# A change to a kernel

A Trainium2 kernel in raw Bass. Each change is traced through the code before it is run; then its result is given, and at the end why.

## The inputs

From the reference program:

~~~python
kernel_name = 'mk_xattn_ffn_d1_seqx_r4_0aba3b'
~~~

The reference program's inputs, by name, type and shape:

~~~text
x: float32 [32, 128, 256]
ctx_1024: float32 [32, 128, 256]
L0_xattn_Wq: float32 [256, 256]
L0_xattn_bq: float32 [256]
L0_xattn_Wk: float32 [256, 256]
L0_xattn_bk: float32 [256]
L0_xattn_Wv: float32 [256, 256]
L0_xattn_bv: float32 [256]
L0_xattn_Wd: float32 [256, 256]
L0_xattn_bd: float32 [256]
L0_ffn_w_red: float32 [256, 16]
L0_ffn_wg: float32 [8, 16]
L0_ffn_W1: float32 [8, 256, 512]
L0_ffn_b1: float32 [8, 512]
L0_ffn_W2: float32 [8, 512, 256]
L0_ffn_b2: float32 [8, 256]
~~~

## The kernel

This version passes the check below. Parts that the changes do not touch are left out, as marked.

~~~python
import concourse.bass as bass
from concourse import mybir
from contextlib import ExitStack
P = 128
C = 256
NH = 16
HD = C // NH
NT = 32
NTOK = NT * P
NE = 8
HID = 512
NG = 16
KC = C // P
KH = HID // P
NS = NT + NE - 1
NSP = NS + 1
ROW = 2 * C + 4
BW = 4 * C
EPS = 1e-5
HALF = NH // 2
W1W = KC * HID + KH
PVH = [(0, 5), (5, 9), (9, 13), (13, 16)]
PVD, PVG = range(len(PVH) - 1), len(PVH) - 1
class Tile:
    def __init__(self, unroll, i, c):
        self.unroll, self.i, self.c, self.par = unroll, i, c, c % 2
    def at(self, k=0):
        return self.c + k if self.i is None else self.i * self.unroll + (self.c + k)
    def slot(self, ring):
        return self.c % ring
    def turn(self, k=0, ring=2):
        n = self.c // ring + k
        return n if self.i is None else self.i * (self.unroll // ring) + n
def build(nc, x, ctx_in, Wq, bq, Wk, bk, Wv, bv, Wd, bd, w_red, wg, W1, b1, W2, b2, out):
    f32, bf16, i32 = mybir.dt.float32, mybir.dt.bfloat16, mybir.dt.int32
    ALU, ACT, AX = mybir.AluOpType, mybir.ActivationFunctionType, mybir.AxisListType.X
    attn_scr = nc.dram_tensor("attn_scr", [NT, NH, P, HD], f32, kind="Internal").ap()
    row_scr = nc.dram_tensor("row_scr", [NTOK, ROW], f32, kind="Internal").ap()
    bias_scr = nc.dram_tensor("bias_scr", [3, BW + NE * C], bf16, kind="Internal").ap()
    NB, B2O = BW + NE * C, BW
    es = ExitStack()
    with es:
        def sb(name, shape, dt=f32):
            return es.enter_context(nc.sbuf_tensor(name, shape, dt))
        sems = {}
        def sem(name):
            if name not in sems:
                sems[name] = es.enter_context(nc.semaphore(name))
            return sems[name]
        w1b = sb("w1b", [P, NE, W1W])
# ... lines 51 to 54 left out
        ones = sb("ones", [P, P], bf16)
        ident = sb("ident", [P, P])
        gate = sb("gate", [P, KC, NE])
        w1s = [sb(f"w1s{k}", [P, W1W]) for k in range(2)]
        half = sb("half", [P, 1])
        tri = sb("tri", [P, P], bf16)
        io_e = sb("io_e", [P, NT, NE])
        io_m = sb("io_m", [P, NE, NT])
        io_r = sb("io_r", [P, P])
        io_k = sb("io_k", [P, NSP])
        io_n = sb("io_n", [P, NT])
        pid = sb("pid", [P, 1])
        seg = sb("seg", [P, NE, NT])
        one8 = sb("one8", [P, NE])
        xt = [sb(f"xt{k}", [P, C]) for k in range(2)]
        ct = [sb(f"ct{k}", [P, C]) for k in range(2)]
        xr = [sb(f"xr{k}", [P, C]) for k in range(2)]
# ... lines 72 to 75 left out
        kk = [sb(f"kk{k}", [P, C]) for k in range(2)]
        prod = [sb(f"prod{k}", [P, HALF, C]) for k in range(2)]
# ... lines 78 to 87 left out
        cat = [sb(f"cat{k}", [P, ROW]) for k in range(2)]
# ... lines 89 to 98 left out
        def bank(name):
            return es.enter_context(nc.psum_tensor(name, [P, 512], f32))
        bT, bQ, bO, bA, bY, bG = (bank(n) for n in ("bT", "bQ", "bO", "bA", "bY", "bG"))
        bKV = [bank("bKV0"), bank("bKV1")]
        programs = {e: [] for e in ("sync", "gpsimd", "vector", "scalar", "tensor")}
        def on_engine(name):
            return programs[name].append
        def done(inst, ev, by=1):
            return inst.then_inc(sem(ev), by)
        def need(eng, ev, n):
            if not isinstance(n, int) or n > 0:
                eng.wait_ge(sem(ev), n)
        wst = [sb(f"wst{w}", [P, KC, C]) for w in range(4)]
        bcol = [C // P] * 4 + [NE * C // P]
        bst, bres, bres2 = (sb(n, [P, NB // P]) for n in ("bst", "bres", "bres2"))
        bsp = sb("bsp", [P, 3, NB // P], bf16)
        wrp = sb("wrp", [P, KC, P])
        wrT = sb("wrT", [P, KC, P])
        wgT = sb("wgT", [NG, NE])
        wgb = sb("wgb", [P, NE * NG])
        wgs = sb("wgs", [P, NE * NG])
        nrm, nr2, nr3, nr4 = (sb(n, [P, NE]) for n in ("nrm", "nr2", "nr3", "nr4"))
        b1s = sb("b1s", [NE * KH, P])
        BIASES = (bq, bk, bv, bd, b2.rearrange("e h -> (e h)"))
        bofs = [sum(bcol[:k]) for k in range(len(bcol))]
        @on_engine("sync")
        def _(eng):
            for w, src in enumerate((Wq, Wk, Wv, Wd)):
                done(eng.dma_start(wst[w][:, :, :], src.rearrange("(a p) c -> p a c", p=P)), f"ld_w{w}", 16)
            need(eng, "pad0", 1)
            done(eng.dma_start(wrp[:, :, 0:NG], w_red.rearrange("(a p) g -> p a g", p=P)), "ld_g", 16)
            done(eng.dma_start(wgb[:, :], wg.rearrange("e g -> (e g)").rearrange("(o n) -> o n", o=1)
                               .broadcast_to((P, NE * NG))), "ld_g", 16)
            with nc.allow_non_contiguous_dma("wg transposed, 128 elements"):
                done(eng.dma_start(wgT[:, :], wg.rearrange("e g -> g e")), "ld_g", 16)
            done(eng.dma_start(b1s[:, :], b1.rearrange("e (k p) -> (e k) p", p=P)), "ld_b1", 16)
        @on_engine("scalar")
        def _(eng):
            for src, o, n in zip(BIASES, bofs, bcol):
                done(eng.dma_start(bst[:, o:o + n], src.rearrange("(p f) -> p f", p=P)), "ld_b", 16)
            need(eng, "bsplit", 1)
            for o, n in zip(bofs, bcol):
                done(eng.dma_start(bias_scr[:, o * P:(o + n) * P].rearrange("k (p f) -> p k f", p=P),
                                   bsp[:, :, o:o + n]), "st_b", 16)
            need(eng, "st_b", 16 * len(bcol))
            need(eng, "const", 1)
            done(eng.dma_start(brow[0:3, :], bias_scr), "ld_br", 16)
            need(eng, "nrm", 1)
            done(eng.activation(nr2[:, :], nrm[:, :], ACT.Sqrt), "nsq")
        @on_engine("gpsimd")
        def _(eng):
            done(eng.memset(wrp[:, :, :], 0.0), "pad0")
            eng.memset(ident[:, :], 0.0)
            eng.memset(tri[:, :], 1.0)
            eng.memset(seg[:, :, :], 1.0)
            done(eng.memset(brow[:, :], 0.0), "filled")
            need(eng, "filled", 1)
            done(eng.affine_select(out=ident[:, :], in_=ident[:, :], compare_op=ALU.not_equal, fill=1.0,
                                   base=0, pattern=[[-1, P]], channel_multiplier=1), "ident")
            eng.affine_select(out=tri[:, :], in_=tri[:, :], compare_op=ALU.is_gt, fill=0.0, base=0,
                              pattern=[[1, P]], channel_multiplier=-1)
            eng.memset(seg[:, :, 0:1], 0.0)
            eng.memset(ones[:, :], 1.0)
            eng.memset(one8[:, :], 1.0)
            for t, pattern, base, per in ((io_e[:, :, :], [[0, NT], [-1, NE]], NE, 0),
                                          (io_m[:, :, :], [[0, NE], [P, NT]], 0, 0),
                                          (io_r[:, :], [[1, P]], 0, 0), (io_k[:, :], [[1, NSP]], 0, 0),
                                          (io_n[:, :], [[1, NT]], 0, 0), (pid[:, :], [[0, 1]], 0, 1)):
                eng.iota(t, pattern, base=base, channel_multiplier=per, allow_small_or_imprecise_dtypes=True)
            done(eng.memset(half[:, :], -0.5), "const")
        @on_engine("vector")
        def _(eng):
            need(eng, "ld_b", 16 * len(bcol))
            done(eng.tensor_copy(bsp[:, 0, :], bst[:, :]), "bpart")
            need(eng, "bpart", 1)
            done(eng.tensor_tensor(bres[:, :], bst[:, :], bsp[:, 0, :], ALU.subtract), "bpart")
            need(eng, "bpart", 2)
            done(eng.tensor_copy(bsp[:, 1, :], bres[:, :]), "bpart")
            need(eng, "bpart", 3)
            done(eng.tensor_tensor(bres2[:, :], bres[:, :], bsp[:, 1, :], ALU.subtract), "bpart")
            need(eng, "bpart", 4)
            done(eng.tensor_copy(bsp[:, 2, :], bres2[:, :]), "bsplit")
            for w in range(4):
                need(eng, "wtr", w + 1)
                done(eng.tensor_copy(wT[:, :, w * C:(w + 1) * C],
                                     wbank[w][:, :].rearrange("p (a c) -> p a c", a=KC)), "wT")
            need(eng, "ld_g", 48)
            done(eng.tensor_tensor(wgs[:, :], wgb[:, :], wgb[:, :], ALU.mult), "gsq")
            need(eng, "gsq", 1)
            done(eng.tensor_reduce(nrm[:, :], wgs[:, :].rearrange("p (e g) -> p e g", e=NE), AX, ALU.add), "nrm")
            need(eng, "wrt", 1)
            done(eng.tensor_copy(wrT[:, :, :], bY[:, 0:C].rearrange("p (a c) -> p a c", a=KC)), "wrTs")
            done(eng.tensor_copy(w1b[:, :, KC * HID:], bY[:, C:C + NE * KH].rearrange("p (e k) -> p e k", e=NE)),
                 "b1T")
            need(eng, "nsq", 1)
            done(eng.tensor_scalar(nr3[:, :], nr2[:, :], 1e-4, None, ALU.max), "nmax")
            need(eng, "nmax", 1)
            done(eng.reciprocal(nr4[:, :], nr3[:, :]), "ninv")
            need(eng, "ninv", 1)
            need(eng, "gmm", 1)
            done(eng.tensor_tensor(gate[:, :, :], bG[:, 0:KC * NE].rearrange("p (a e) -> p a e", a=KC),
                                   nr4[:, :].unsqueeze(1).broadcast_to((P, KC, NE)), ALU.mult), "gate")
            for k in range(2):
                done(eng.memset(cat[k][:, 2 * C:ROW], 0.0), "cat0")
        wbank = (bO, bKV[0], bKV[1], bA)
        @on_engine("tensor")
        def _(eng):
            need(eng, "ident", 1)
            for w in range(4):
                need(eng, f"ld_w{w}", 16)
                for a in range(KC):
                    for c in range(KC):
                        i_ = eng.transpose(wbank[w][:, c * C + a * P:c * C + (a + 1) * P],
                                           wst[w][:, a, c * P:(c + 1) * P], ident[:, :])
                done(i_, "wtr")
            need(eng, "ld_g", 48)
            for a in range(KC):
                eng.transpose(bY[:, a * P:(a + 1) * P], wrp[:, a, :], ident[:, :])
            need(eng, "ld_b1", 16)
            done(eng.transpose(bY[:, C:C + NE * KH], b1s[:, :], ident[0:NE * KH, 0:NE * KH]), "wrt")
            need(eng, "wrTs", 1)
            for a in range(KC):
                i_ = eng.matmul(bG[:, a * NE:(a + 1) * NE], wrT[0:NG, a, :], wgT[:, :], start=True, stop=True)
            done(i_, "gmm")
            need(eng, "wT", 4)
            need(eng, "b1T", 1)
            need(eng, "ld_br", 16)
            need(eng, "gate", 1)
            need(eng, "const", 1)
        LAGS, FIRST = 6, 8
        def steps(eng, body, total, first, lags, unroll=2, lead=0):
            def step(i, c):
                def on(lag):
                    n = Tile(unroll, i, c - lag)
                    return n if i is not None or 0 <= c - lag < total else None
                body(on)
            last = first + (total - lead - first) // unroll * unroll
            for c in range(first):
                step(None, c)
            with eng.Fori(0, (last - first) // unroll) as i:
                for u in range(unroll):
                    step(i, first + u)
            for c in range(last, total + lags):
                step(None, c)
        @on_engine("sync")
        def _(eng):
            def experts(e):
                done(eng.dma_start(w1b[:, e, 0:KC * HID].rearrange("p (k h) -> p k h", k=KC),
                                   W1[e].rearrange("(k p) h -> p k h", p=P)), "ld_moe", 16)
                done(eng.dma_start(w2[:, e * KH * C:(e + 1) * KH * C].rearrange("p (k c) -> p k c", k=KH),
                                   W2[e].rearrange("(k p) c -> p k c", p=P)), "ld_moe", 16)
            def body(on):
                nxt, a, e, c, g = on(-1), on(0), on(3), on(4), on(6)
                if g:
                    need(eng, "score", g.at(1))
                    done(eng.dma_start(row_scr[bass.ds(g.at() * P, P), :], cat[g.par][:, :]),
                         f"st_r{g.par}", 16)
                if nxt:
                    need(eng, "xn", nxt.at(-1))
                    done(eng.dma_start(xt[nxt.par][:, :], x[nxt.at()]), f"ld_x{nxt.par}", 16)
                    need(eng, "tr_c", nxt.at(-1))
                    done(eng.dma_start(ct[nxt.par][:, :], ctx_in[nxt.at()]), f"ld_c{nxt.par}", 16)
                if a and a.i is None and 0 <= a.c < NE:
                    experts(a.c)
                if c:
                    need(eng, "x2", c.at(-1))
                    done(eng.dma_start(xr[c.par][:, :], x[c.at()]), f"ld_xr{c.par}", 16)
                if e:
                    need(eng, "onorm", e.at(1))
                    done(eng.dma_start(attn_scr[e.at()].rearrange("i t d -> t i d"), ao[e.par][:, :, :]),
                         f"st_a{e.par}", 16)
                    need(eng, f"st_a{e.par}", e.turn(1) * 16)
                    need(eng, "tr_a", e.at(-1))
                    done(eng.dma_start(ar[e.par][:, :], attn_scr[e.at()]
                                       .rearrange("i (a b) d -> (i a) (b d)", b=NH)), f"ld_a{e.par}", 16)
            body(lambda lag: Tile(2, None, 0) if lag == -1 else None)
            steps(eng, body, NT, FIRST, LAGS, lead=1)
            for k in range(2):
                need(eng, f"st_r{k}", NT // 2 * 16)
        def pv_mult(eng, b, g):
            lo, hi = PVH[g]
            need(eng, f"pvm{g}", b.at(0))
            done(eng.tensor_tensor(
                pv[g][:, :, :].rearrange("p j (i d) -> p j i d", i=NH),
                vs[b.par][:, lo * HD:hi * HD].rearrange("p (j d) -> p j d", d=HD)
                .unsqueeze(2).broadcast_to((P, hi - lo, NH, HD)),
                pr[:, :, lo:hi].rearrange("p i j -> p j i")
                .unsqueeze(3).broadcast_to((P, hi - lo, NH, HD)), ALU.mult), f"pv{g}")
        @on_engine("gpsimd")
        def _(eng):
            def power(n, w):
                if n:
                    need(eng, f"ve{w}", n.at(1))
                    need(eng, "xn" if w == 0 else "x2n", n.at(0))
                    done(eng.tensor_tensor(rs[w][:, :], ve[w][:, :], half[:, :], ALU.pow), f"rs{w}")
                    need(eng, f"rs{w}", n.at(1))
                    done(eng.tensor_tensor(nb[w][:, :], nm[w][:, :], rs[w][:, :], ALU.mult), f"nb{w}")
            def products(n, h):
                if n:
                    if h == 0:
                        need(eng, "kcp", n.at(1))
                    need(eng, f"qkred{h}", n.at(0))
                    done(eng.tensor_tensor(
                        prod[h][:, :, :].rearrange("p i (j d) -> p i j d", j=NH),
                        q[n.par][:, h * HALF * HD:(h + 1) * HALF * HD].rearrange("p (i d) -> p i d", d=HD)
                        .unsqueeze(2).broadcast_to((P, HALF, NH, HD)),
                        kk[n.par][:, :].rearrange("p (j d) -> p j d", d=HD)
                        .unsqueeze(1).broadcast_to((P, HALF, NH, HD)), ALU.mult), f"qk{h}")
            def body(on):
                power(on(5), 1)
                power(on(0), 0)
                products(on(1), 0)
                b = on(2)
                if b:
                    need(eng, "vcp", b.at(1))
                    need(eng, "exp", b.at(1))
                    pv_mult(eng, b, PVG)
                products(on(1), 1)
            steps(eng, body, NT, FIRST, LAGS)
        @on_engine("vector")
        def _(eng):
            def body(on):
                a, b, e, c, d = (on(k) for k in (0, 2, 3, 4, 5))
                def qk_sum(h):
                    need(eng, f"qk{h}", b.at(1))
                    done(eng.tensor_reduce(lg[:, h * HALF:(h + 1) * HALF, :],
                                           prod[h][:, :, :].rearrange("p i (j d) -> p i j d", j=NH),
                                           AX, ALU.add), f"qkred{h}")
# ... lines 327 to 337 left out
                    qk_sum(0)
                if a:
                    moments(a, 0)
                if b:
                    qk_sum(1)
                    need(eng, "qkred1", b.at(1))
                    done(eng.tensor_reduce(mx[:, :], lg[:, :, :], AX, ALU.max), "mx")
                    need(eng, "mx", b.at(1))
                    done(eng.tensor_tensor(lg[:, :, :], lg[:, :, :],
                                           mx[:, :].unsqueeze(2).broadcast_to((P, NH, NH)),
                                           ALU.subtract), "lsub")
                if c:
                    need(eng, f"ld_xr{c.par}", c.turn(1) * 16)
                    need(eng, "wd", c.at(1))
                    need(eng, f"st_r{c.par}", c.turn(0) * 16)
                    done(eng.tensor_tensor(cat[c.par][:, C:2 * C], bY[:, 0:C], xr[c.par][:, :], ALU.add), "x2")
                if e:
                    need(eng, f"pvm{PVD[-1]}", e.at(1))
                    need(eng, f"st_a{e.par}", e.turn(0) * 16)
                    need(eng, "rsm", e.at(1))
                    done(eng.tensor_tensor(ao[e.par][:, :, :], bO[:, 0:C].rearrange("p (i d) -> p i d", i=NH),
                                           rsm[:, :].unsqueeze(2).broadcast_to((P, NH, HD)), ALU.mult), "onorm")
                if c:
                    need(eng, "x2", c.at(1))
                    done(eng.bn_stats(st[1][:, :], cat[c.par][:, C:2 * C]), "st1")
                    need(eng, "st1", c.at(1))
# ... lines 364 to 386 left out
        def _(eng):
            def normed(n, w, out_, in_, ev):
                need(eng, f"nb{w}", n.at(1))
                done(eng.activation(out_, in_, ACT.Identity, bias=nb[w][:, :], scale=rs[w][:, :]), ev)
            def body(on):
                a, v, b, c, d = (on(k) for k in (0, 1, 2, 4, 5))
                if d:
# ... lines 394 to 429 left out
                    need(eng, "gsub", d.at(1))
                    done(eng.activation(ge[:, :], glog[:, d.at(), :], ACT.Exp, accum_out=gs[:, :]), "gexp")
            steps(eng, body, NT, FIRST, LAGS)
        @on_engine("tensor")
        def _(eng):
            def bias(dst, off, n):
                return eng.matmul(dst, ones[:, :], brow[:, off:off + n], start=True, stop=False)
            def body(on):
# ... lines 438 to 459 left out
                if d:
                    need(eng, "x2n", d.at(1))
                    need(eng, "gsub", d.at(0))
                    for k in range(KC):
                        i_ = eng.transpose(bG[:, k * P:(k + 1) * P], cat[d.par][:, k * P:(k + 1) * P],
                                           ident[:, :])
                    done(i_, "tr_g")
# ... lines 467 to 484 left out
                    done(i_, "glg")
                if a:
                    need(eng, "qcp", a.at(0))
                    bias(bQ[:, 0:C], 0, C)
                    need(eng, "vcp", a.at(-1))
                    need(eng, "kcp", a.at(-1))
                    bias(bKV[a.par][:, :], C, 2 * C)
# ... lines 492 to 496 left out
                        i_ = eng.matmul(bKV[a.par][:, :], xcT[:, KC + k, :], wT[:, k, C:3 * C],
                                        start=False, stop=(k == KC - 1))
                    done(i_, "kv")
                if b:
                    need(eng, "onorm", b.at(0))
                    for g in (0, PVG, 1, 2):
                        pv_sum(g)
            steps(eng, body, NT, FIRST, LAGS)
        def fl(t):
            return t[:, :, :].rearrange("p a b -> p (a b)")
        r0, r1 = fl(prod[0]), fl(prod[1])
        oh = sb("oh", [P, NT, NE], bf16)
        idg = sb("idg", [P, NSP], i32)
        ids = sb("ids", [P, NSP], i32)
        texp = sb("texp", [P, NSP], i32)
        key = r0[:, 1024:1280].rearrange("p (n e) -> p n e", e=NE)
        top = r0[:, 1280:1280 + NT]
        tot = r0[:, 1312:1568].rearrange("p (e n) -> p e n", e=NE)
        inc = r0[:, 1568:1824].rearrange("p (e n) -> p e n", e=NE)
        til = r0[:, 1824:1824 + NE]
        tinc = r0[:, 1840:1840 + NE]
        texc = r0[:, 1856:1856 + NE]
        gtm = r1[:, 0:256].rearrange("p (e m) -> p e m", e=NE)
        exc = r1[:, 256:512].rearrange("p (e n) -> p e n", e=NE)
        slot = r1[:, 512:768].rearrange("p (n e) -> p n e", e=NE)
        pos = r1[:, 768:800]
        posr = r1[:, 800:832]
        posk = r1[:, 832:864]
        pint = r1[:, 864:896].bitcast(i32)
        pir = r1[:, 896:928].bitcast(i32)
        pik = r1[:, 928:960].bitcast(i32)
# ... lines 528 to 531 left out
        emp = r1[:, 1400:1400 + NSP]
        inv2 = r1[:, 1440:1440 + NSP]
        selr = [pv[k][:, 0:4, :].rearrange("p a b -> p (a b)").bitcast(bf16)
                .rearrange("p (n r) -> p n r", r=P) for k in range(2)]
        selk = [t.bitcast(bf16)[:, 0:16 * 3 * NSP].rearrange("p (n w k) -> p n w k", w=3, k=NSP)
                for t in (fl(pv[2]), w1s[0][:, 0:KC * HID])]
        @on_engine("vector")
        def _(eng):
            steps_ = [0]
            def then(i_):
                steps_[0] += 1
                done(i_, "rv")
                need(eng, "rv", steps_[0])
# ... lines 545 to 548 left out
            done(eng.tensor_tensor(oh[:, :, :], key, top.unsqueeze(2).broadcast_to((P, NT, NE)),
                                   ALU.is_equal), "oh")
            need(eng, "cnt", 1)
            then(eng.tensor_copy(tot, bT[:, 0:NT * NE].rearrange("p (n e) -> p e n", e=NE)))
            then(eng.tensor_tensor_scan(inc.rearrange("p e n -> p (e n)"), seg[:, :, :].rearrange("p e n -> p (e n)"),
                                        tot.rearrange("p e n -> p (e n)"), 0.0, ALU.mult, ALU.add))
            then(eng.tensor_tensor(gtm, inc[:, :, NT - 1:NT].broadcast_to((P, NE, NT)), io_m[:, :, :], ALU.is_gt))
            then(eng.tensor_reduce(til, gtm, AX, ALU.add))
            then(eng.tensor_tensor_scan(tinc, one8[:, :], til, 0.0, ALU.mult, ALU.add))
            then(eng.tensor_tensor(tcmp, tinc.unsqueeze(1).broadcast_to((P, NSP, NE)),
                                   io_k[:, :].unsqueeze(2).broadcast_to((P, NSP, NE)), ALU.is_le))
            then(eng.tensor_reduce(tsum, tcmp, AX, ALU.add))
            then(eng.tensor_scalar(tmin, tsum, float(NE - 1), None, ALU.min))
            done(eng.tensor_copy(texp[:, :], tmin), "texp")
            then(eng.tensor_tensor(texc, tinc, til, ALU.subtract))
            then(eng.tensor_tensor(exc, inc, tot, ALU.subtract))
            then(eng.scalar_tensor_tensor(inc, texc.unsqueeze(2).broadcast_to((P, NE, NT)), float(P), exc,
                                          ALU.mult, ALU.add))
            then(eng.tensor_tensor(slot, bQ[:, 0:NT * NE].rearrange("p (n e) -> p n e", e=NE),
                                   inc.rearrange("p e n -> p n e"), ALU.add))
            then(eng.tensor_tensor(slot, slot, oh[:, :, :], ALU.mult))
            then(eng.tensor_reduce(pos, slot, AX, ALU.add))
            then(eng.tensor_copy(pint, pos))
            then(eng.tensor_scalar(pir, pint, P - 1, None, ALU.bitwise_and))
            then(eng.tensor_scalar(pik, pint, P.bit_length() - 1, None, ALU.logical_shift_right))
            then(eng.tensor_copy(posr, pir))
            then(eng.tensor_copy(posk, pik))
            for k in range(2):
                n = slice(k * 16, k * 16 + 16)
                done(eng.tensor_tensor(selr[k], io_r[:, :].unsqueeze(1).broadcast_to((P, 16, P)),
                                       posr[:, n].unsqueeze(2).broadcast_to((P, 16, P)), ALU.is_equal), "selr")
                then(eng.tensor_tensor(selk[k][:, :, 0, :], io_k[:, :].unsqueeze(1).broadcast_to((P, 16, NSP)),
                                       posk[:, n].unsqueeze(2).broadcast_to((P, 16, NSP)), ALU.is_equal))
                done(eng.tensor_scalar(selk[k][:, :, 1, :], selk[k][:, :, 0, :], pid[:, :], None, ALU.mult), "selp")
                done(eng.tensor_tensor(selk[k][:, :, 2, :], selk[k][:, :, 0, :],
                                       io_n[:, n].unsqueeze(2).broadcast_to((P, 16, NSP)), ALU.mult), "selk")
            need(eng, "invmm", 1)
            then(eng.tensor_copy(inv2, bO[:, NSP:2 * NSP]))
            then(eng.scalar_tensor_tensor(inv, bO[:, 2 * NSP:3 * NSP], float(P), inv2, ALU.mult, ALU.add))
# ... lines 588 to 592 left out
        def _(eng):
            need(eng, "oh", 1)
            need(eng, "xcT", NT)
            need(eng, "qcp", NT)
            need(eng, "onorm", NT)
            ohf = oh[:, :, :].rearrange("p n e -> p (n e)")
            eng.matmul(bQ[:, 0:NT * NE], tri[:, :], ohf, start=True, stop=True)
            done(eng.matmul(bT[:, 0:NT * NE], ones[:, :], ohf, start=True, stop=True), "cnt")
            for n in range(NT):
                k = n // 16
                if n % 16 == 0:
                    need(eng, "selk", k + 1)
                i_ = eng.matmul(bO[:, 0:3 * NSP], selr[k][:, n % 16, :],
                                selk[k][:, n % 16, :, :].rearrange("p w k -> p (w k)"),
                                start=(n == 0), stop=(n == NT - 1))
            done(i_, "invmm")
        RB, FIRSTB, LAGSB = 4, 8, 4
# ... lines 610 to 618 left out
        def _(eng):
            def hold(k):
                eng.tensor_tensor(held[:, k:k + 1], half[:, :], half[:, :], ALU.add)
            need(eng, "inv", 2)
            for k in range(2):
                need(eng, f"st_r{k}", NT // 2 * 16)
            def body(on):
                a, c = on(0), on(4)
                if a:
# ... lines 628 to 690 left out
        def _(eng):
            def body(on):
                a = on(2)
                if a:
                    need(eng, "up", a.at(1))
                    need(eng, "down", a.at(-1))
                    for k in range(KH):
                        i_ = eng.activation(hT[a.par][:, k, :], bH[a.par][:, k * P:(k + 1) * P], ACT.Gelu,
                                            bias=w1s[a.par][:, KC * HID + k:KC * HID + k + 1])
                    done(i_, "gel")
            steps(eng, body, NS, FIRSTB, LAGSB, RB)
        @on_engine("vector")
        def _(eng):
            need(eng, "texp", 1)
            need(eng, "ld_moe", 16 * 2 * NE)
            def body(on):
                x_, b = on(1), on(3)
                if x_:
                    ex = eng.value_load(texp[0:1, bass.ds(x_.at(), 1)], min_val=0, max_val=NE - 1)
                    need(eng, "gel", x_.at(-1))
                    done(eng.tensor_scalar(w1s[x_.par][:, :], w1f[:, bass.ds(ex * W1W, W1W)], 1.0, None,
                                           ALU.mult), "w1s")
                    need(eng, "gtr", x_.at(1))
                    need(eng, "up", x_.at(-1))
                    done(eng.tensor_copy(gT[x_.par][:, :, :],
                                         bX[x_.par][:, 0:C].rearrange("p (a c) -> p a c", a=KC)), "gT")
                if b:
                    k = b.slot(RB)
                    need(eng, "down", b.at(1))
                    need(eng, f"sca{k}", b.turn(0, RB) * 16)
                    done(eng.scalar_tensor_tensor(yo[k][:, :], bYB[b.par][:, 0:C], gr[k][:, 2 * C:2 * C + 1],
                                                  gr[k][:, C:2 * C], ALU.mult, ALU.add), "yo")
            steps(eng, body, NS, FIRSTB, LAGSB, RB)
# ... lines 724 to 728 left out
_INS = ["x", "ctx_1024", "L0_xattn_Wq", "L0_xattn_bq", "L0_xattn_Wk", "L0_xattn_bk", "L0_xattn_Wv",
        "L0_xattn_bv", "L0_xattn_Wd", "L0_xattn_bd", "L0_ffn_w_red", "L0_ffn_wg", "L0_ffn_W1",
        "L0_ffn_b1", "L0_ffn_W2", "L0_ffn_b2"]
def kernel(**inputs):
# ... lines 733 to 737 left out
    for name in _INS:
        a = np.ascontiguousarray(inputs[name])
        arrays[f"in_{name}"] = a
        args.append(nc.dram_tensor(f"in_{name}", a.shape, mybir.dt.from_np(a.dtype), kind="ExternalInput").ap())
    out = nc.dram_tensor("out", [NTOK, C], mybir.dt.float32, kind="ExternalOutput").ap()
# ... lines 743 to 746 left out
~~~

## The check

Each version is built for the chip and then run in the instruction-level simulator with its race detector on. The run must end, and the outputs must be finite and agree with the reference within bounds. A version can fail by a data race, a semaphore race, a deadlock, NaN or inf, wrong values, a read of memory that it has not written, or a refusal by the build. The simulator fills memory that was never written with NaN and refuses most reads of bytes that still belong to an earlier tile.

## Change 1, to the kernel above

~~~diff
--- before.py
+++ after.py
@@ -57,12 +57,13 @@
         gate = sb("gate", [P, KC, NE])
         w1s = [sb(f"w1s{k}", [P, W1W]) for k in range(2)]
         half = sb("half", [P, 1])
+        half8 = sb("half8", [P, NE])
         tri = sb("tri", [P, P], bf16)
         io_e = sb("io_e", [P, NT, NE])
         io_m = sb("io_m", [P, NE, NT])
-        io_r = sb("io_r", [P, P])
-        io_k = sb("io_k", [P, NSP])
-        io_n = sb("io_n", [P, NT])
+        io_r = sb("io_r", [P, P, NT // 2], bf16)
+        io_k = sb("io_k", [P, NSP, NT // 2], bf16)
+        io_n = sb("io_n", [P, NT], bf16)
         pid = sb("pid", [P, 1])
         seg = sb("seg", [P, NE, NT])
         one8 = sb("one8", [P, NE])
@@ -109,21 +110,25 @@
             if not isinstance(n, int) or n > 0:
                 eng.wait_ge(sem(ev), n)
         wst = [sb(f"wst{w}", [P, KC, C]) for w in range(4)]
-        bcol = [C // P] * 4 + [NE * C // P]
-        bst, bres, bres2 = (sb(n, [P, NB // P]) for n in ("bst", "bres", "bres2"))
-        bsp = sb("bsp", [P, 3, NB // P], bf16)
+        NR = NB // P
+        bst, bres, bres2 = (sb(n, [NR, P]) for n in ("bst", "bres", "bres2"))
+        bsp = sb("bsp", [NR, 3, P], bf16)
         wrp = sb("wrp", [P, KC, P])
         wrT = sb("wrT", [P, KC, P])
         wgT = sb("wgT", [NG, NE])
         wgb = sb("wgb", [P, NE * NG])
         wgs = sb("wgs", [P, NE * NG])
-        nrm, nr2, nr3, nr4 = (sb(n, [P, NE]) for n in ("nrm", "nr2", "nr3", "nr4"))
+        nr2, nrm, nri = (sb(n, [P, NE]) for n in ("nr2", "nrm", "nri"))
+        warm = sb("warm", [P, 2])
         b1s = sb("b1s", [NE * KH, P])
-        BIASES = (bq, bk, bv, bd, b2.rearrange("e h -> (e h)"))
-        bofs = [sum(bcol[:k]) for k in range(len(bcol))]
+        BIASES = ((bq, 0, C), (bk, C, C), (bv, 2 * C, C), (bd, 3 * C, C),
+                  (b2.rearrange("e h -> (e h)"), B2O, NE * C))
         @on_engine("sync")
         def _(eng):
+            done(eng.dma_start(xt[0][:, :], x[0]), "ld_x0", 16)
             for w, src in enumerate((Wq, Wk, Wv, Wd)):
+                if w == 1:
+                    done(eng.dma_start(ct[0][:, :], ctx_in[0]), "ld_c0", 16)
                 done(eng.dma_start(wst[w][:, :, :], src.rearrange("(a p) c -> p a c", p=P)), f"ld_w{w}", 16)
             need(eng, "pad0", 1)
             done(eng.dma_start(wrp[:, :, 0:NG], w_red.rearrange("(a p) g -> p a g", p=P)), "ld_g", 16)
@@ -134,41 +139,57 @@
             done(eng.dma_start(b1s[:, :], b1.rearrange("e (k p) -> (e k) p", p=P)), "ld_b1", 16)
         @on_engine("scalar")
         def _(eng):
-            for src, o, n in zip(BIASES, bofs, bcol):
-                done(eng.dma_start(bst[:, o:o + n], src.rearrange("(p f) -> p f", p=P)), "ld_b", 16)
+            for src, o, n in BIASES:
+                done(eng.dma_start(bst[o // P:(o + n) // P, :], src.rearrange("(r c) -> r c", c=P)), "ld_b", 16)
+            need(eng, "filled", 1)
             need(eng, "bsplit", 1)
-            for o, n in zip(bofs, bcol):
-                done(eng.dma_start(bias_scr[:, o * P:(o + n) * P].rearrange("k (p f) -> p k f", p=P),
-                                   bsp[:, :, o:o + n]), "st_b", 16)
-            need(eng, "st_b", 16 * len(bcol))
-            need(eng, "const", 1)
+            done(eng.dma_start(bias_scr.rearrange("k (r c) -> r k c", c=P), bsp[:, :, :]), "st_b", 16)
+            need(eng, "st_b", 16)
             done(eng.dma_start(brow[0:3, :], bias_scr), "ld_br", 16)
-            need(eng, "nrm", 1)
-            done(eng.activation(nr2[:, :], nrm[:, :], ACT.Sqrt), "nsq")
+            eng.activation(warm[:, 0:1], half[:, :], ACT.Exp)
         @on_engine("gpsimd")
         def _(eng):
             done(eng.memset(wrp[:, :, :], 0.0), "pad0")
+            eng.memset(half[:, :], -0.5)
             eng.memset(ident[:, :], 0.0)
-            eng.memset(tri[:, :], 1.0)
+            eng.memset(tri[:, :], 0.0)
             eng.memset(seg[:, :, :], 1.0)
             done(eng.memset(brow[:, :], 0.0), "filled")
             need(eng, "filled", 1)
             done(eng.affine_select(out=ident[:, :], in_=ident[:, :], compare_op=ALU.not_equal, fill=1.0,
                                    base=0, pattern=[[-1, P]], channel_multiplier=1), "ident")
-            eng.affine_select(out=tri[:, :], in_=tri[:, :], compare_op=ALU.is_gt, fill=0.0, base=0,
+            eng.affine_select(out=tri[:, :], in_=tri[:, :], compare_op=ALU.is_gt, fill=-1.0, base=0,
                               pattern=[[1, P]], channel_multiplier=-1)
             eng.memset(seg[:, :, 0:1], 0.0)
             eng.memset(ones[:, :], 1.0)
             eng.memset(one8[:, :], 1.0)
             for t, pattern, base, per in ((io_e[:, :, :], [[0, NT], [-1, NE]], NE, 0),
                                           (io_m[:, :, :], [[0, NE], [P, NT]], 0, 0),
-                                          (io_r[:, :], [[1, P]], 0, 0), (io_k[:, :], [[1, NSP]], 0, 0),
+                                          (io_r[:, :, :], [[1, P], [0, NT // 2]], 0, 0),
+                                          (io_k[:, :, :], [[1, NSP], [0, NT // 2]], 0, 0),
                                           (io_n[:, :], [[1, NT]], 0, 0), (pid[:, :], [[0, 1]], 0, 1)):
                 eng.iota(t, pattern, base=base, channel_multiplier=per, allow_small_or_imprecise_dtypes=True)
-            done(eng.memset(half[:, :], -0.5), "const")
+            done(eng.memset(half8[:, :], -0.5), "const")
+        def fold_gate(eng):
+            need(eng, "ld_g", 48)
+            done(eng.tensor_tensor(wgs[:, :], wgb[:, :], wgb[:, :], ALU.mult), "gsq")
+            need(eng, "gsq", 1)
+            done(eng.tensor_reduce(nr2[:, :], wgs[:, :].rearrange("p (e g) -> p e g", e=NE), AX, ALU.add), "nr2")
+            need(eng, "nr2", 1)
+            done(eng.tensor_scalar(nrm[:, :], nr2[:, :], 1e-8, None, ALU.max), "nmax")
+            need(eng, "wrt", 1)
+            done(eng.tensor_copy(wrT[:, :, :], bY[:, 0:C].rearrange("p (a c) -> p a c", a=KC)), "wrTs")
+            done(eng.tensor_copy(w1b[:, :, KC * HID:], bY[:, C:C + NE * KH].rearrange("p (e k) -> p e k", e=NE)),
+                 "b1T")
+            need(eng, "gpow", 1)
+            need(eng, "gmm", 1)
+            done(eng.tensor_tensor(gate[:, :, :], bG[:, 0:KC * NE].rearrange("p (a e) -> p a e", a=KC),
+                                   nri[:, :].unsqueeze(1).broadcast_to((P, KC, NE)), ALU.mult), "gate")
+            for k in range(2):
+                done(eng.memset(cat[k][:, 2 * C:ROW], 0.0), "cat0")
         @on_engine("vector")
         def _(eng):
-            need(eng, "ld_b", 16 * len(bcol))
+            need(eng, "ld_b", 16 * len(BIASES))
             done(eng.tensor_copy(bsp[:, 0, :], bst[:, :]), "bpart")
             need(eng, "bpart", 1)
             done(eng.tensor_tensor(bres[:, :], bst[:, :], bsp[:, 0, :], ALU.subtract), "bpart")
@@ -182,35 +203,8 @@
                 need(eng, "wtr", w + 1)
                 done(eng.tensor_copy(wT[:, :, w * C:(w + 1) * C],
                                      wbank[w][:, :].rearrange("p (a c) -> p a c", a=KC)), "wT")
-            need(eng, "ld_g", 48)
-            done(eng.tensor_tensor(wgs[:, :], wgb[:, :], wgb[:, :], ALU.mult), "gsq")
-            need(eng, "gsq", 1)
-            done(eng.tensor_reduce(nrm[:, :], wgs[:, :].rearrange("p (e g) -> p e g", e=NE), AX, ALU.add), "nrm")
-            need(eng, "wrt", 1)
-            done(eng.tensor_copy(wrT[:, :, :], bY[:, 0:C].rearrange("p (a c) -> p a c", a=KC)), "wrTs")
-            done(eng.tensor_copy(w1b[:, :, KC * HID:], bY[:, C:C + NE * KH].rearrange("p (e k) -> p e k", e=NE)),
-                 "b1T")
-            need(eng, "nsq", 1)
-            done(eng.tensor_scalar(nr3[:, :], nr2[:, :], 1e-4, None, ALU.max), "nmax")
-            need(eng, "nmax", 1)
-            done(eng.reciprocal(nr4[:, :], nr3[:, :]), "ninv")
-            need(eng, "ninv", 1)
-            need(eng, "gmm", 1)
-            done(eng.tensor_tensor(gate[:, :, :], bG[:, 0:KC * NE].rearrange("p (a e) -> p a e", a=KC),
-                                   nr4[:, :].unsqueeze(1).broadcast_to((P, KC, NE)), ALU.mult), "gate")
-            for k in range(2):
-                done(eng.memset(cat[k][:, 2 * C:ROW], 0.0), "cat0")
         wbank = (bO, bKV[0], bKV[1], bA)
-        @on_engine("tensor")
-        def _(eng):
-            need(eng, "ident", 1)
-            for w in range(4):
-                need(eng, f"ld_w{w}", 16)
-                for a in range(KC):
-                    for c in range(KC):
-                        i_ = eng.transpose(wbank[w][:, c * C + a * P:c * C + (a + 1) * P],
-                                           wst[w][:, a, c * P:(c + 1) * P], ident[:, :])
-                done(i_, "wtr")
+        def gate_products(eng):
             need(eng, "ld_g", 48)
             for a in range(KC):
                 eng.transpose(bY[:, a * P:(a + 1) * P], wrp[:, a, :], ident[:, :])
@@ -220,11 +214,17 @@
             for a in range(KC):
                 i_ = eng.matmul(bG[:, a * NE:(a + 1) * NE], wrT[0:NG, a, :], wgT[:, :], start=True, stop=True)
             done(i_, "gmm")
+        @on_engine("tensor")
+        def _(eng):
+            need(eng, "ident", 1)
+            for w in range(4):
+                need(eng, f"ld_w{w}", 16)
+                for a in range(KC):
+                    for c in range(KC):
+                        i_ = eng.transpose(wbank[w][:, c * C + a * P:c * C + (a + 1) * P],
+                                           wst[w][:, a, c * P:(c + 1) * P], ident[:, :])
+                done(i_, "wtr")
             need(eng, "wT", 4)
-            need(eng, "b1T", 1)
-            need(eng, "ld_br", 16)
-            need(eng, "gate", 1)
-            need(eng, "const", 1)
         LAGS, FIRST = 6, 8
         def steps(eng, body, total, first, lags, unroll=2, lead=0):
             def step(i, c):
@@ -271,10 +271,21 @@
                     need(eng, "tr_a", e.at(-1))
                     done(eng.dma_start(ar[e.par][:, :], attn_scr[e.at()]
                                        .rearrange("i (a b) d -> (i a) (b d)", b=NH)), f"ld_a{e.par}", 16)
-            body(lambda lag: Tile(2, None, 0) if lag == -1 else None)
             steps(eng, body, NT, FIRST, LAGS, lead=1)
             for k in range(2):
                 need(eng, f"st_r{k}", NT // 2 * 16)
+        def products(eng, n, h):
+            if h == 0 or (n.i is None and n.c == 0):
+                need(eng, "kcp", n.at(1))
+            need(eng, f"qkred{h}", n.at(0))
+            done(eng.tensor_tensor(
+                prod[h][:, :, :].rearrange("p i (j d) -> p i j d", j=NH),
+                q[n.par][:, h * HALF * HD:(h + 1) * HALF * HD].rearrange("p (i d) -> p i d", d=HD)
+                .unsqueeze(2).broadcast_to((P, HALF, NH, HD)),
+                kk[n.par][:, :].rearrange("p (j d) -> p j d", d=HD)
+                .unsqueeze(1).broadcast_to((P, HALF, NH, HD)), ALU.mult), f"qk{h}")
+        def on_dve(n):
+            return n.i is None and n.c == 0
         def pv_mult(eng, b, g):
             lo, hi = PVH[g]
             need(eng, f"pvm{g}", b.at(0))
@@ -293,32 +304,28 @@
                     done(eng.tensor_tensor(rs[w][:, :], ve[w][:, :], half[:, :], ALU.pow), f"rs{w}")
                     need(eng, f"rs{w}", n.at(1))
                     done(eng.tensor_tensor(nb[w][:, :], nm[w][:, :], rs[w][:, :], ALU.mult), f"nb{w}")
-            def products(n, h):
-                if n:
-                    if h == 0:
-                        need(eng, "kcp", n.at(1))
-                    need(eng, f"qkred{h}", n.at(0))
-                    done(eng.tensor_tensor(
-                        prod[h][:, :, :].rearrange("p i (j d) -> p i j d", j=NH),
-                        q[n.par][:, h * HALF * HD:(h + 1) * HALF * HD].rearrange("p (i d) -> p i d", d=HD)
-                        .unsqueeze(2).broadcast_to((P, HALF, NH, HD)),
-                        kk[n.par][:, :].rearrange("p (j d) -> p j d", d=HD)
-                        .unsqueeze(1).broadcast_to((P, HALF, NH, HD)), ALU.mult), f"qk{h}")
             def body(on):
                 power(on(5), 1)
-                power(on(0), 0)
-                products(on(1), 0)
-                b = on(2)
+                a = on(0)
+                power(a, 0)
+                if a and a.i is None and a.c == 1:
+                    need(eng, "nmax", 1)
+                    need(eng, "const", 1)
+                    done(eng.tensor_tensor(nri[:, :], nrm[:, :], half8[:, :], ALU.pow), "gpow")
+                v, b = on(1), on(2)
+                if v:
+                    products(eng, v, 0)
                 if b:
                     need(eng, "vcp", b.at(1))
                     need(eng, "exp", b.at(1))
                     pv_mult(eng, b, PVG)
-                products(on(1), 1)
+                if v and not on_dve(v):
+                    products(eng, v, 1)
             steps(eng, body, NT, FIRST, LAGS)
         @on_engine("vector")
         def _(eng):
             def body(on):
-                a, b, e, c, d = (on(k) for k in (0, 2, 3, 4, 5))
+                a, v, b, e, c, d = (on(k) for k in (0, 1, 2, 3, 4, 5))
                 def qk_sum(h):
                     need(eng, f"qk{h}", b.at(1))
                     done(eng.tensor_reduce(lg[:, h * HALF:(h + 1) * HALF, :],
@@ -338,6 +345,10 @@
                     qk_sum(0)
                 if a:
                     moments(a, 0)
+                    if a.i is None and a.c == 0:
+                        fold_gate(eng)
+                if v and on_dve(v):
+                    products(eng, v, 1)
                 if b:
                     qk_sum(1)
                     need(eng, "qkred1", b.at(1))
@@ -346,17 +357,17 @@
                     done(eng.tensor_tensor(lg[:, :, :], lg[:, :, :],
                                            mx[:, :].unsqueeze(2).broadcast_to((P, NH, NH)),
                                            ALU.subtract), "lsub")
-                if c:
-                    need(eng, f"ld_xr{c.par}", c.turn(1) * 16)
-                    need(eng, "wd", c.at(1))
-                    need(eng, f"st_r{c.par}", c.turn(0) * 16)
-                    done(eng.tensor_tensor(cat[c.par][:, C:2 * C], bY[:, 0:C], xr[c.par][:, :], ALU.add), "x2")
                 if e:
                     need(eng, f"pvm{PVD[-1]}", e.at(1))
                     need(eng, f"st_a{e.par}", e.turn(0) * 16)
                     need(eng, "rsm", e.at(1))
                     done(eng.tensor_tensor(ao[e.par][:, :, :], bO[:, 0:C].rearrange("p (i d) -> p i d", i=NH),
                                            rsm[:, :].unsqueeze(2).broadcast_to((P, NH, HD)), ALU.mult), "onorm")
+                if c:
+                    need(eng, f"ld_xr{c.par}", c.turn(1) * 16)
+                    need(eng, "wd", c.at(1))
+                    need(eng, f"st_r{c.par}", c.turn(0) * 16)
+                    done(eng.tensor_tensor(cat[c.par][:, C:2 * C], bY[:, 0:C], xr[c.par][:, :], ALU.add), "x2")
                 if c:
                     need(eng, "x2", c.at(1))
                     done(eng.bn_stats(st[1][:, :], cat[c.par][:, C:2 * C]), "st1")
@@ -430,6 +441,7 @@
                     need(eng, "gsub", d.at(1))
                     done(eng.activation(ge[:, :], glog[:, d.at(), :], ACT.Exp, accum_out=gs[:, :]), "gexp")
             steps(eng, body, NT, FIRST, LAGS)
+            eng.activation(warm[:, 1:2], half[:, :], ACT.Gelu)
         @on_engine("tensor")
         def _(eng):
             def bias(dst, off, n):
@@ -460,6 +472,8 @@
                 if d:
                     need(eng, "x2n", d.at(1))
                     need(eng, "gsub", d.at(0))
+                    if d.i is None and d.c == 0:
+                        need(eng, "gate", 1)
                     for k in range(KC):
                         i_ = eng.transpose(bG[:, k * P:(k + 1) * P], cat[d.par][:, k * P:(k + 1) * P],
                                            ident[:, :])
@@ -485,6 +499,9 @@
                     done(i_, "glg")
                 if a:
                     need(eng, "qcp", a.at(0))
+                    if a.i is None and a.c == 0:
+                        need(eng, "ld_br", 16)
+                        need(eng, "const", 1)
                     bias(bQ[:, 0:C], 0, C)
                     need(eng, "vcp", a.at(-1))
                     need(eng, "kcp", a.at(-1))
@@ -497,6 +514,8 @@
                         i_ = eng.matmul(bKV[a.par][:, :], xcT[:, KC + k, :], wT[:, k, C:3 * C],
                                         start=False, stop=(k == KC - 1))
                     done(i_, "kv")
+                    if a.i is None and a.c == 0:
+                        gate_products(eng)
                 if b:
                     need(eng, "onorm", b.at(0))
                     for g in (0, PVG, 1, 2):
@@ -511,17 +530,17 @@
         texp = sb("texp", [P, NSP], i32)
         key = r0[:, 1024:1280].rearrange("p (n e) -> p n e", e=NE)
         top = r0[:, 1280:1280 + NT]
-        tot = r0[:, 1312:1568].rearrange("p (e n) -> p e n", e=NE)
         inc = r0[:, 1568:1824].rearrange("p (e n) -> p e n", e=NE)
         til = r0[:, 1824:1824 + NE]
         tinc = r0[:, 1840:1840 + NE]
         texc = r0[:, 1856:1856 + NE]
         gtm = r1[:, 0:256].rearrange("p (e m) -> p e m", e=NE)
         exc = r1[:, 256:512].rearrange("p (e n) -> p e n", e=NE)
-        slot = r1[:, 512:768].rearrange("p (n e) -> p n e", e=NE)
+        slot = r1[:, 512:768].rearrange("p (e n) -> p e n", e=NE)
+        ohe = oh[:, :, :].rearrange("p n e -> p e n")
         pos = r1[:, 768:800]
-        posr = r1[:, 800:832]
-        posk = r1[:, 832:864]
+        posr = r1[:, 800:832].bitcast(bf16)[:, 0:NT]
+        posk = r1[:, 832:864].bitcast(bf16)[:, 0:NT]
         pint = r1[:, 864:896].bitcast(i32)
         pir = r1[:, 896:928].bitcast(i32)
         pik = r1[:, 928:960].bitcast(i32)
@@ -532,8 +551,8 @@
         emp = r1[:, 1400:1400 + NSP]
         inv2 = r1[:, 1440:1440 + NSP]
         selr = [pv[k][:, 0:4, :].rearrange("p a b -> p (a b)").bitcast(bf16)
-                .rearrange("p (n r) -> p n r", r=P) for k in range(2)]
-        selk = [t.bitcast(bf16)[:, 0:16 * 3 * NSP].rearrange("p (n w k) -> p n w k", w=3, k=NSP)
+                .rearrange("p (r n) -> p r n", r=P) for k in range(2)]
+        selk = [t.bitcast(bf16)[:, 0:16 * 3 * NSP].rearrange("p (w k n) -> p w k n", w=3, k=NSP)
                 for t in (fl(pv[2]), w1s[0][:, 0:KC * HID])]
         @on_engine("vector")
         def _(eng):
@@ -549,39 +568,37 @@
             done(eng.tensor_tensor(oh[:, :, :], key, top.unsqueeze(2).broadcast_to((P, NT, NE)),
                                    ALU.is_equal), "oh")
             need(eng, "cnt", 1)
-            then(eng.tensor_copy(tot, bT[:, 0:NT * NE].rearrange("p (n e) -> p e n", e=NE)))
             then(eng.tensor_tensor_scan(inc.rearrange("p e n -> p (e n)"), seg[:, :, :].rearrange("p e n -> p (e n)"),
-                                        tot.rearrange("p e n -> p (e n)"), 0.0, ALU.mult, ALU.add))
+                                        bT[:, 0:NT * NE], 0.0, ALU.mult, ALU.add))
             then(eng.tensor_tensor(gtm, inc[:, :, NT - 1:NT].broadcast_to((P, NE, NT)), io_m[:, :, :], ALU.is_gt))
             then(eng.tensor_reduce(til, gtm, AX, ALU.add))
             then(eng.tensor_tensor_scan(tinc, one8[:, :], til, 0.0, ALU.mult, ALU.add))
             then(eng.tensor_tensor(tcmp, tinc.unsqueeze(1).broadcast_to((P, NSP, NE)),
-                                   io_k[:, :].unsqueeze(2).broadcast_to((P, NSP, NE)), ALU.is_le))
+                                   io_k[:, :, 0:1].broadcast_to((P, NSP, NE)), ALU.is_le))
             then(eng.tensor_reduce(tsum, tcmp, AX, ALU.add))
             then(eng.tensor_scalar(tmin, tsum, float(NE - 1), None, ALU.min))
             done(eng.tensor_copy(texp[:, :], tmin), "texp")
             then(eng.tensor_tensor(texc, tinc, til, ALU.subtract))
-            then(eng.tensor_tensor(exc, inc, tot, ALU.subtract))
-            then(eng.scalar_tensor_tensor(inc, texc.unsqueeze(2).broadcast_to((P, NE, NT)), float(P), exc,
+            then(eng.scalar_tensor_tensor(exc, texc.unsqueeze(2).broadcast_to((P, NE, NT)), float(P), inc,
                                           ALU.mult, ALU.add))
-            then(eng.tensor_tensor(slot, bQ[:, 0:NT * NE].rearrange("p (n e) -> p n e", e=NE),
-                                   inc.rearrange("p e n -> p n e"), ALU.add))
-            then(eng.tensor_tensor(slot, slot, oh[:, :, :], ALU.mult))
-            then(eng.tensor_reduce(pos, slot, AX, ALU.add))
+            then(eng.tensor_tensor(slot, bQ[:, 0:NT * NE].rearrange("p (e n) -> p e n", e=NE), exc, ALU.add))
+            then(eng.tensor_tensor(slot, slot, ohe, ALU.mult))
+            then(eng.tensor_reduce(pos, slot.rearrange("p e n -> p n e"), AX, ALU.add))
             then(eng.tensor_copy(pint, pos))
             then(eng.tensor_scalar(pir, pint, P - 1, None, ALU.bitwise_and))
             then(eng.tensor_scalar(pik, pint, P.bit_length() - 1, None, ALU.logical_shift_right))
             then(eng.tensor_copy(posr, pir))
             then(eng.tensor_copy(posk, pik))
+            NH2 = NT // 2
             for k in range(2):
-                n = slice(k * 16, k * 16 + 16)
-                done(eng.tensor_tensor(selr[k], io_r[:, :].unsqueeze(1).broadcast_to((P, 16, P)),
-                                       posr[:, n].unsqueeze(2).broadcast_to((P, 16, P)), ALU.is_equal), "selr")
-                then(eng.tensor_tensor(selk[k][:, :, 0, :], io_k[:, :].unsqueeze(1).broadcast_to((P, 16, NSP)),
-                                       posk[:, n].unsqueeze(2).broadcast_to((P, 16, NSP)), ALU.is_equal))
-                done(eng.tensor_scalar(selk[k][:, :, 1, :], selk[k][:, :, 0, :], pid[:, :], None, ALU.mult), "selp")
-                done(eng.tensor_tensor(selk[k][:, :, 2, :], selk[k][:, :, 0, :],
-                                       io_n[:, n].unsqueeze(2).broadcast_to((P, 16, NSP)), ALU.mult), "selk")
+                n = slice(k * NH2, (k + 1) * NH2)
+                done(eng.tensor_tensor(selr[k], io_r[:, :, :], posr[:, n].unsqueeze(1).broadcast_to((P, P, NH2)),
+                                       ALU.is_equal), "selr")
+                then(eng.tensor_tensor(selk[k][:, 0, :, :], io_k[:, :, :],
+                                       posk[:, n].unsqueeze(1).broadcast_to((P, NSP, NH2)), ALU.is_equal))
+                done(eng.tensor_scalar(selk[k][:, 1, :, :], selk[k][:, 0, :, :], pid[:, :], None, ALU.mult), "selp")
+                done(eng.tensor_tensor(selk[k][:, 2, :, :], selk[k][:, 0, :, :],
+                                       io_n[:, n].unsqueeze(1).broadcast_to((P, NSP, NH2)), ALU.mult), "selk")
             need(eng, "invmm", 1)
             then(eng.tensor_copy(inv2, bO[:, NSP:2 * NSP]))
             then(eng.scalar_tensor_tensor(inv, bO[:, 2 * NSP:3 * NSP], float(P), inv2, ALU.mult, ALU.add))
@@ -595,15 +612,14 @@
             need(eng, "xcT", NT)
             need(eng, "qcp", NT)
             need(eng, "onorm", NT)
-            ohf = oh[:, :, :].rearrange("p n e -> p (n e)")
-            eng.matmul(bQ[:, 0:NT * NE], tri[:, :], ohf, start=True, stop=True)
-            done(eng.matmul(bT[:, 0:NT * NE], ones[:, :], ohf, start=True, stop=True), "cnt")
+            eng.matmul(bQ[:, 0:NT * NE], tri[:, :], ohe, start=True, stop=True)
+            done(eng.matmul(bT[:, 0:NT * NE], ones[:, :], ohe, start=True, stop=True), "cnt")
             for n in range(NT):
                 k = n // 16
                 if n % 16 == 0:
                     need(eng, "selk", k + 1)
-                i_ = eng.matmul(bO[:, 0:3 * NSP], selr[k][:, n % 16, :],
-                                selk[k][:, n % 16, :, :].rearrange("p w k -> p (w k)"),
+                i_ = eng.matmul(bO[:, 0:3 * NSP], selr[k][:, :, n % 16],
+                                selk[k][:, :, :, n % 16].rearrange("p w k -> p (w k)"),
                                 start=(n == 0), stop=(n == NT - 1))
             done(i_, "invmm")
         RB, FIRSTB, LAGSB = 4, 8, 4
~~~

### Trace

1. Hunks in order.
 - Buffers: adds `half8`; `io_r` becomes [128,128,16] bf16, `io_k` [128,40,16] bf16, `io_n` bf16.
 - Bias staging `bst`, `bres`, `bres2`, `bsp` becomes row form with `NR` = 24; `nrm`, `nr2`, `nr3`, `nr4` become `nr2`/`nrm`/`nri`, and `warm` is added.
 - Sync loads `xt[0]`, `ct[0]` in the setup; the extra `body(...)` call goes.
 - Scalar: one `st_b` store, a `filled` wait, a warm Exp; the Sqrt goes.
 - Gpsimd setup: `half` early, `tri` becomes 0/-1, `const` now follows `half8`.
 - Gate setup moves: `fold_gate` into vector tile 0, `gate_products` into tensor tile 0, a power (`gpow`) into gpsimd at tile 1.
 - Tensor's setup waits `b1T`, `ld_br`, `gate`, `const` leave; three return at tile 0.
 - `products` of tile 0, h=1, moves to vector; `onorm` goes before `x2`.
 - Routing: `tot` goes, layouts become (e n), `selr`/`selk` have n innermost.

2. Bias rows. NB = 1024 + 2048 = 3072, so 24 rows of 128. The five loads fill rows 0-1, 2-3, 4-5, 6-7, 8-23, all inside [24,128]. Vector waits `16 * len(BIASES)` = 80, the full count of five DMAs. The store maps `bsp[r,k,c]` to `bias_scr[k, r*128+c]`, the same flat order as before. `need(eng, "st_b", 16)` is the full count of one DMA, before `brow[0:3]` is loaded. `filled` precedes that load, so the memset of `brow` is done. Correct.

3. `warm` reads `half`. Is it written? `eng.memset(half[:, :], -0.5)` stands before the `filled` memset on gpsimd. The Trainium skill, on the GPSIMD engine, says each core starts the next instruction as it finishes its share of the last; completion of `filled` needs all eight cores, so each has passed the `half` memset. Scalar waits `filled`.

4. First loads. `ld_x0` is raised by the setup DMA, then by tile 2's load; tile 1 comes through `nxt` at step 0. The removed prelude loaded exactly tile 0's two buffers. Nothing is lost.

5. Gate setup, tensor side. At tile 0, after `done(i_, "kv")`, `gate_products` waits `ld_g` 48, transposes into bY, waits `ld_b1` and raises `wrt`. It then waits `wrTs` before the `bG` matmuls and `gmm`. Vector must therefore reach `wrTs` while tensor is in its step 0.

6. Gate setup, vector side. At step 0, `a.c == 0`:
   `moments(a, 0)` then `fold_gate(eng)`.
   In `fold_gate`: `gsq`, `nr2`, `nmax` are raised from `ld_g` alone; then `wrt` 1, `wrTs`, `b1T`; then `need(eng, "gpow", 1)`. Vector cannot pass to step 1 until `gpow` is 1. The queue of waits on one engine is walked in program order.

7. Who raises `gpow`? Only gpsimd:
   `power(a, 0)`
   `if a and a.i is None and a.c == 1:`
   then `nmax`, `const`, and the tensor_tensor with `"gpow"`.
   Gpsimd step 0: `on(5)` is None, a is tile 0, `power` waits `ve0` >= 1 and passes after vector's tile 0 moments. The branch is not taken, since c is 0. `on(1)` and `on(2)` have c -1 and -2, outside the range, so None. Gpsimd goes to step 1.
   Gpsimd step 1: a is tile 1. `power(a, 0)` runs first: `need(eng, "ve0", n.at(1))` is `ve0` >= 2, then `xn` >= 1.

8. Question: can `ve0` reach 2 while vector sits in `fold_gate` of step 0? The producer for w=0 is `moments(a, 0)`, called once per step with that step's tile; tile 1's call is in step 1. `moments` itself is left out. Its count is fixed by its consumer: `power` for tile 0 waits 1, for tile 1 waits 2, so one increment per tile is the scheme, and statistics of tile 1 cannot come from the call for tile 0. The printed vector setup has no `ve0`.
   So vector waits `gpow`, gpsimd waits `ve0` >= 2 ahead of the instruction that raises `gpow`, and `ve0` >= 2 lies behind vector's wait. The cycle does not depend on timing. Values at the stop: `ve0` 1, `gpow` 0, `nmax` 1.

9. Could the check `a.c == 1` be met without passing `power`? The `power` call is the line above with the same `a`, and its body waits whenever n is a Tile; a Tile object has no falsy form. Nothing skips it. FIRST is 8, so steps 0 and 1 are both unrolled, with i None.

10. Remaining places, briefly. `qk1` has two producers now: vector for tile 0, gpsimd from tile 1. Gpsimd's tile 1 h=1 waits `qkred1` >= 1, raised after vector consumed `qk1` >= 1, so the increments are ordered.
   `gate` is awaited by tensor at d.c 0, before the `bG` transposes overwrite the bank.

11. Routing arithmetic. New `tri` holds -1 where p >= j, so bQ is (exclusive prefix - tile total), and `exc` = texc*128 + inc with inc inclusive; the sum equals the earlier inc - tot + prefix. bT is already in (e n), matching `seg`; the scan has one PSUM input. `posr` <= 127 and `posk` <= 39 are exact in bf16. `selk[:, :, :, n]` has strides 640 and 16 elements for w and k, which merge since 40*16 = 640. These agree.

12. Space. `io_r` grows from 512 to 4096 bytes, `io_k` from 160 to 1280, the bias staging by about 2 KiB. The total cannot be formed because allocations are left out.

13. Weighing. Bias staging, `qk1` and routing close on their lines. The `gpow`/`ve0` cycle is met on every schedule in the first two steps, before any output is written. The forecast is that the run stops in a deadlock between vector in `fold_gate` and gpsimd in `power` of tile 1, with tensor and scalar starving behind them.

Verdict before the run: it deadlocks (chance of passing: 4 in 100).

### Result

The version deadlocked.

~~~text
DeadlockException: Deadlock detected!
simulate(): machine quiescent with 30 timeline(s) still parked — deadlock:
  Core 0: PL waits for DVE, DVE waits for PL.
  The program has branches, so an instruction said to be still to come may never run.
  Core 0: PL is stuck at I-324 (EventSemaphore, just before kernel.py:304): ve0 (Sem129) is 1 and must be >= 2. DVE I-881 (TensorScalarPtr, kernel.py:339) would add 1, but comes 8 instructions after I-870, where DVE
~~~

## Trying a fix

Step 8 of the trace found this: PL is parked in `power` of tile 1 on `ve0` 1, needing 2, while DVE's missing increment comes 8 instructions past I-870, likely the `gpow` wait; the message is cut there. Raising `gpow` at tile 0 breaks the cycle.

~~~diff
--- before.py
+++ after.py
@@ -309,5 +309,5 @@
                 a = on(0)
                 power(a, 0)
-                if a and a.i is None and a.c == 1:
+                if a and a.i is None and a.c == 0:
                     need(eng, "nmax", 1)
                     need(eng, "const", 1)
~~~

At step 0 `power` needs only `ve0` 1, and `nmax` needs only `ld_g`; both precede `wrt` and `gpow` on the vector engine, so `gpow` no longer depends on tile 1. No count or buffer changes. The remaining risk is the `wrt` wait: if a left-out vector copy behind `fold_gate` feeds `kv`, a second deadlock shows. The printed lines suggest scalar does that copying, so a pass is likely. Chance of passing: 85 in 100.

The patched version passed the check.

The run confirms that raising `gpow` at tile 0 ends the cycle, in the simulator and not on a chip, and that the left-out lines hid no second deadlock. The patch cures the fault and undoes none of the change; gpsimd's tile 1 `power` now stands behind `nmax`. By the printed lines, the same block above `power(a, 0)` at tile 1 would also do; that was not run. "needs only `ve0` 1" omits its own `rs0`; scalar's copying was guessed.

## Why change 1 failed

Each engine has its own instruction stream and passes its waits in program order, so a wait must not depend on what its engine issues later. Before the change the gate chain ran in vector's setup against scalar's `nsq`, whose earlier waits need nothing that vector issues after its own. A chip would hang too (not run): the Trainium skill's page on debugging hangs names unsatisfiable semaphore waits.

The trace in hindsight. The forecast was right. Steps 6 to 8 decided it. Step 8 rested on the left-out body of `moments`, inferring one `ve0` per tile; the message agrees with that. The failing run stopped before the lines of step 10 and the routing instructions of step 11; those of steps 2 and 3 had run by then, but no output was compared. The patched version's pass supports them for the simulator, since the patch leaves those lines alone, though no run tested any of them by itself. The total that step 12 could not form did fit, since the version was built and reached the simulator. The trace named no second fault, and none showed.

To carry over. When a wait on another engine, or the instruction that raises its event, is added or moved, list every wait that the other engine passes before it raises the event, and check that none of them needs, directly or through a further engine, an increment that the waiting engine issues later.
